# A change to a kernel

A Trainium2 kernel in raw Bass. Each change is traced through the code before it is run; then its result is given, and at the end why.

## The inputs

The reference program's inputs, by name, type and shape:

~~~text
L0_attn_x: float32 [4, 512, 128]
L0_attn_qkv_w: float32 [384, 128]
L0_attn_qkv_b: float32 [384]
L0_attn_proj_w: float32 [128, 128]
L0_attn_proj_b: float32 [128]
L0_ffn_w_gate: int32 [384, 128]
L0_ffn_w_up: int32 [384, 128]
L0_ffn_w_down: int32 [128, 384]
L1_attn_Wq: float32 [128, 128]
L1_attn_bq: float32 [128]
L1_attn_Wk: float32 [128, 128]
L1_attn_bk: float32 [128]
L1_attn_Wv: float32 [128, 128]
L1_attn_bv: float32 [128]
L1_attn_Wo: float32 [128, 128]
L1_attn_bo: float32 [128]
L1_attn_src_blocks: int32 [3]
L1_attn_tgt_blocks: int32 [3]
L1_ffn_gate_w: float32 [8, 128]
L1_ffn_gate_proj_w: float32 [8, 256, 128]
L1_ffn_up_proj_w: float32 [8, 256, 128]
L1_ffn_down_proj_w: float32 [8, 128, 256]
~~~

## The kernel

This version passes the check below. Parts that the changes do not touch are left out, as marked.

~~~python
from contextlib import ExitStack
import concourse.bass as bass
from concourse import mybir
F32 = mybir.dt.float32
BF16 = mybir.dt.bfloat16
I32 = mybir.dt.int32
ALU = mybir.AluOpType
ACT = mybir.ActivationFunctionType
AX_X = mybir.AxisListType.X
P = 128
EPS = 1e-5
MASKED = -1e30
def build(nc, x, wq, wk, wv, bq, bk, bv, wo, bo, wg_T, wu_T, wd_T, src_blocks, tgt_blocks, router_T, eg_T, eu_T,
          ed_T, out):
    B, S, D = x.shape
    H, HD = 16, 8
    NT = S // P
    U = 2 * B
    HID = wg_T.shape[1]
    HB = HID // P
    E, EH = eg_T.shape[1], eg_T.shape[2]
# ... lines 22 to 38 left out
    with ExitStack() as ctx:
        def sb(name, shape, dt=F32):
            return ctx.enter_context(nc.sbuf_tensor(name, shape, dt))
        def sem(name):
            return ctx.enter_context(nc.semaphore(name))
# ... lines 44 to 61 left out
        w_router = sb("w_router", [P, E])
# ... lines 63 to 80 left out
        xnT = [sb(f"xnT{i}", [P, S]) for i in range(4)]
# ... lines 82 to 95 left out
        th = sb("th", [P, 2, S])
        h_all = sb("h_all", [P, 2 * EB * PLACES])
        h0_T = h_all[:, 0:HB * S].rearrange("p (i t) -> p i t", t=S)
        h1_T = h_all[:].rearrange("p (n i t) -> p n i t", n=2, i=EB)
        places = [sb(f"places{i}", [P, JE, D]) for i in range(2)]
        meta = sb("meta", [P, E, JE, 2])
        places_T = [sb(f"places_T{i}", [P, PLACES]) for i in range(2)]
        y_sb = [sb(f"y_sb{i}", [P, JE, D]) for i in range(2)]
        zero_f = sb("zero_f", [P, ROW])
        empty = sb("empty", [P, E * JE, 2])
        warm = sb("warm", [P, NT])
        neg_one = sb("neg_one", [P, NT])
        before = sb("before", [P, E, E], BF16)
        lg_top = sb("lg_top", [P, NT])
        r_t = sb("r_t", [P, NT, E])
        r_e = sb("r_e", [P, NT, E])
        r_z = sb("r_z", [P, NT, E // 2])
        r_p = sb("r_p", [P, NT, E])
        ahead = sb("ahead", [P, NT, E, E])
        beaten = sb("beaten", [P, 2, NT, E, E], BF16)
        oh = sb("oh", [P, NT, 2, E], BF16)
        top_p = sb("top_p", [P, NT, 2, E])
        top_s = sb("top_s", [P, 2, NT])
        top_w = sb("top_w", [P, NT, 2])
        rk = sb("rk", [P, NT, 2 * E])
        ranks = sb("ranks", [P, 2, NT, 2 * E])
        carry = sb("carry", [P, NT + 1, 2 * E])
        place_base = sb("place_base", [P, NT, 2, E])
        dest_0 = sb("dest_0", [P, NT, 2])
        dump_0 = sb("dump_0", [P, NT, 2])
        sel = sb("sel", [P, 2, NT, 2, E])
        pl = sb("pl", [P, 8, NT, 2])
        place_i = sb("place_i", [P, B, NT, 2], I32)
        ps = ctx.enter_context(nc.psum_tensor("ps", [P, 8, 512], F32))
# ... lines 130 to 135 stand in the diff
        emptied = sem("emptied")
        empty_ready = sem("empty_ready")
        loaded = sem("loaded")
        x_loaded = [sem(f"x_loaded{b}") for b in range(B)]
        zeros = sem("zeros")
        consts = sem("consts")
        rows_set = sem("rows_set")
        cleared = sem("cleared")
        warmed = sem("warmed")
        first_ready = sem("first_ready")
        ready = sem("ready")
        pool_setup = sem("pool_setup")
        mask_in = sem("mask_in")
        mask_links = sem("mask_links")
        mask_ready = sem("mask_ready")
        mask_rows = sem("mask_rows")
        v_bias_ps = sem("v_bias_ps")
        v_bias_added = sem("v_bias_added")
        stats_done = sem("stats_done")
        mv_ready = sem("mv_ready")
        rstd_ready = sem("rstd_ready")
        xn_ready = sem("xn_ready")
        xnT_ps = sem("xnT_ps")
        xnT_ready = sem("xnT_ready")
        qk_ps = sem("qk_ps")
        qk_f_ready = sem("qk_f_ready")
        rest_ready = sem("rest_ready")
        part_ready = sem("part_ready")
        z_written = sem("z_written")
        first_rows = sem("first_rows")
        qk_rows = [sem(f"qk_rows{i}") for i in range(3)]
        v_ps = sem("v_ps")
        v_read = sem("v_read")
        max_ps = sem("max_ps")
# ... lines 170 to 173 left out
        mT_ready = sem("mT_ready")
        m_rows = [sem(f"m_rows{i}") for i in range(2)]
        st_ps = sem("st_ps")
        exp_done = sem("exp_done")
# ... lines 178 to 186 left out
        unit_done = sem("unit_done")
# ... lines 188 to 205 left out
        logit_ps = sem("logit_ps")
        lg_max = sem("lg_max")
        lg_ready = sem("lg_ready")
# ... lines 209 to 214 left out
        SLOTS_U = 16
# ... lines 216 to 219 left out
        def layer(u):
            return u // B
        def seq(u):
            return u % B
# ... lines 224 to 229 left out
        def reads_of(u):
            return 16 * sum(4 if layer(v) == 0 else 32 for v in range(u % 3, u + 1, 3))
# ... lines 232 to 245 left out
        def expert_work_at(u, slot):
# ... lines 247 to 249 left out
            if u == U - 1:
                a = 2 * (SLOTS_U - EXPERTS_FROM) + 3 * slot
# ... lines 252 to 254 left out
        for u in range(U):
            for slot in range(SLOTS_U):
                for jj in range(2):
                    taken.append(("score", 2 * (SLOTS_U * u + slot) + jj))
# ... lines 259 to 266 left out
        def take_pair(pe, kind, n):
            i = turn[kind, n]
            if i >= 3:
                before, m = taken[i - 3]
                left = {"score": exp_done, "max": max_read, "gate0": h_ready[0], "gate1": h_ready[1],
# ... lines 272 to 274 left out
        def across(pair, a, z):
            return ps[:, 2 * pair:2 * pair + 2, :].rearrange("p k n -> p (k n)")[:, a:z]
# ... lines 277 to 301 left out
        def load_results(sp, b):
            if b == 0:
                sp.wait_ge(y_sent[0], 16 * JE * (E // 2))
                sp.wait_ge(y_sent[1], 16 * JE * (E // 2))
                sp.wait_ge(pv_done, SLOTS_U * (U - 1))
# ... lines 307 to 323 left out
        def operand_reads_0(sp, p):
            sp.wait_ge(z_written, 16 * Z_WRITES * (p + 1))
            if p >= 3:
                sp.wait_ge(exp_done, 32 * (p - 2))
# ... lines 328 to 339 left out
        def operand_reads_1(sp, p, half):
            if half == 0:
                sp.wait_ge(z_written, 16 * Z_WRITES * (p + 1))
                sp.wait_ge(exp_done, 32 * (p - 2))
# ... lines 344 to 353 left out
        def max_rows(sp, u, a):
            sp.wait_ge(mT_ready, 2 * u + a + 1)
# ... lines 356 to 359 left out
        def sync_unit(sp, u):
# ... lines 361 to 368 left out
            if p < U:
                operand_writes(sp, p, 0)
                operand_writes(sp, p, 1)
                if layer(p) == 0:
# ... lines 373 to 376 left out
                for e in range(4, 7):
                    load_places(sp, e)
            if n < U:
                max_rows(sp, n, 0)
            if u == U - 2:
                load_places(sp, 7)
            if p < U and layer(p) == 1:
                operand_reads_1(sp, p, 1)
            if u == 0:
                empty_places(sp)
        def deviation(pool, p):
            pool.wait_ge(mv_ready, p + 1)
            pool.tensor_tensor(var_eps[:], mv[:, :, 1], eps_t[:], ALU.add).then_inc(rstd_ready, 1)
            pool.wait_ge(rstd_ready, 2 * p + 1)
            if p >= 1:
                pool.wait_ge(xn_ready, p)
            pool.tensor_tensor(rstd[:], var_eps[:], neg_half[:], ALU.pow).then_inc(rstd_ready, 1)
        def normalize(eng, p):
            eng.wait_ge(rstd_ready, 2 * p + 2)
            if p >= 2:
                eng.wait_ge(xnT_ps, p - 1)
            if p >= B + 2:
                eng.wait_ge(scattered, 16 * 2 * NT * (p - 1 - B))
            for t in range(NT):
                last = eng.tensor_scalar(xe[p % 2][:, t, 0, 0:D], xs[p][:, t, :], mv[:, t, 0:1], rstd[:, t:t + 1],
                                         ALU.subtract, ALU.mult)
            last.then_inc(xn_ready, 1)
        def second_rows(pool, p):
            pool.wait_ge(xn_ready, p + 1)
            pool.tensor_copy(xe[p % 2][:, :, 1, 0:D], xe[p % 2][:, :, 0, 0:D]).then_inc(xn_twice, 1)
        def scatter(pool, p, tiles, u, slot):
            b = seq(p)
            if b == 0 and tiles[0] == 0:
                pool.wait_ge(emptied, N_EMPTIED)
# ... lines 411 to 417 stand in the diff
        def send_results(pool, e):
            if e == 0:
                pool.wait_ge(meta_in, 16 * E)
            pool.wait_ge(y_copied, e + 1)
            for j in range(JE):
                pool.indirect_dma_start(out=y_tokens[:], out_offset=bass.IndirectOffsetOnAxis(
                    ap=meta[:].bitcast(I32)[:, e, j, 0:1], axis=0), in_=y_sb[e % 2][:, j, :],
                    in_offset=None).then_inc(y_sent[e % 2], 16)
        def parts(eng, p, side):
            base, k = 6 * p + 3 * side, 2 * p + side
            f = qk_f[:, side, :]
            eng.wait_ge(qk_f_ready, k + 1)
            if p >= 1:
                eng.wait_ge(z_written, 16 * Z_WRITES * p)
            eng.tensor_copy(part[0][:, side, :], f).then_inc(part_ready, 1)
            eng.wait_ge(part_ready, base + 1)
            eng.tensor_tensor(f, f, part[0][:, side, :], ALU.subtract).then_inc(rest_ready, 1)
            eng.wait_ge(rest_ready, k + 1)
            eng.tensor_copy(part[1][:, side, :], f).then_inc(part_ready, 1)
            eng.wait_ge(part_ready, base + 2)
            eng.tensor_tensor(part[2][:, side, :], f, part[1][:, side, :], ALU.subtract).then_inc(part_ready, 1)
        def split_max(pool, u, a):
            bt = 2 * u + a
            m, r = (v[:, a].rearrange("p t (h j) -> p t h j", h=2) for v in (mx, mr))
            q = mp[:, a]
            pool.wait_ge(max_read, PAIRS_U // 2 * (bt + 1))
            if bt >= 2:
                pool.wait_ge(mT_ps, bt - 1)
            pool.tensor_copy(q[:, :, :, 0, :], m).then_inc(m_chain, 1)
            pool.wait_ge(m_chain, 3 * bt + 1)
            pool.tensor_tensor(r, m, q[:, :, :, 0, :], ALU.subtract).then_inc(m_chain, 1)
            pool.wait_ge(m_chain, 3 * bt + 2)
            pool.tensor_copy(q[:, :, :, 1, :], r).then_inc(m_chain, 1)
            pool.wait_ge(m_chain, 3 * bt + 3)
            pool.tensor_tensor(q[:, :, :, 2, :], r, q[:, :, :, 1, :], ALU.subtract).then_inc(m_split, 1)
        def residual_base(pool, u):
            L = layer(u)
            if L == 1:
                pool.wait_ge(unit_done, u - B + 1)
# ... lines 457 to 475 left out
        def choose_experts(pool, u, chain):
            b = seq(u)
# ... lines 478 to 496 left out
            chain.step(pool.tensor_tensor(top_s[:, 0], top_p[:, :, 0, 0], top_p[:, :, 1, 0], ALU.add))
            chain.step(pool.tensor_scalar(top_s[:, 1], top_s[:, 0], 1e-9, None, ALU.add))
            chain.step(pool.tensor_tensor(top_s[:, 0], top_s[:, 1], neg_one[:], ALU.pow))
            chain.step(pool.tensor_tensor(top_w[:], top_p[:, :, :, 0],
                                          top_s[:, 0].unsqueeze(2).to_broadcast([P, NT, 2]), ALU.mult))
        def places_of(pool, u, chain):
            b = seq(u)
            pool.wait_ge(rank_read, b + 1)
            for t in range(NT):
                chain.step(pool.tensor_tensor(carry[:, t + 1, :], carry[:, t, :], ranks[:, 1, t, :], ALU.add))
            chain.step(pool.tensor_tensor(rk[:], ranks[:, 0], carry[:, 0:NT, :], ALU.add))
            rk4 = rk[:].rearrange("p t (k e) -> p t k e", e=E)
            pool.tensor_copy(carry[:, 0, :], carry[:, NT, :])
            pool.tensor_tensor(sel[:, 1], place_base[:], oh[:], ALU.mult)
            chain.step(pool.tensor_tensor(sel[:, 0], rk4, oh[:], ALU.mult))
            both = sel[:].rearrange("p i t k e -> p (i t k) e")
            fold(pool, chain, both, both, ALU.add)
            my, base = sel[:, 0, :, :, 0], sel[:, 1, :, :, 0]
            keep, place, dump = (pl[:, i] for i in range(3))
            pool.tensor_scalar(keep, my, float(CAP), None, ALU.is_le)
            pool.tensor_scalar(dump, dump_0[:], float(b * S), None, ALU.add)
            if b >= 2:
                pool.wait_ge(scattered, 16 * 2 * NT * (b - 1))
            pool.tensor_scalar(xe[u % 2][:].bitcast(I32)[:, :, :, D], dest_0[:], float(b * S), None, ALU.add)
            chain.step(pool.tensor_tensor(place, my, base, ALU.add))
            pool.tensor_tensor(xe[u % 2][:, :, :, D + 1], top_w[:], keep, ALU.mult)
            chain.step(pool.tensor_tensor(pl[:, 3], place, dump, ALU.subtract))
            chain.step(pool.tensor_tensor(pl[:, 4], pl[:, 3], keep, ALU.mult))
            chain.step(pool.tensor_tensor(pl[:, 5], pl[:, 4], dump, ALU.add))
            pool.tensor_copy(place_i[:, b], pl[:, 5]).then_inc(place_ready, 1)
        def pool_unit(pool, u, route, masks):
            n, p, f = u + 1, u + 2, u + 3
            spread = n < U - 1 and layer(n) == 1
            if u == U - 1:
# ... lines 531 to 537 stand in the diff
                empty_setup_pool(pool)
            if u == 1:
                pool.wait_ge(loaded, N_LOAD)
# ... lines 541 to 572 stand in the diff
                last = pe.transpose(ps[:, bank, t * P:(t + 1) * P], xe[p % 2][:, t, 0, 0:D], ident[:])
            last.then_inc(xnT_ps, 1)
        def qk_mm(pe, p, side, bank):
            pe.wait_ge(xnT_ready, p + 1)
            w = (w_q, w_k)[side][layer(p)]
            pe.matmul(ps[:, bank, :], w[:], xnT[p % 4][:], start=True, stop=True).then_inc(qk_ps, 1)
        def v_mms(pe, p, bank):
            if layer(p) == 0:
                for t in range(NT):
                    tok = slice(t * P, (t + 1) * P)
                    last = pe.matmul(ps[:, bank, tok], xnT[p % 4][:, tok], w_v[0][:], start=True, stop=True)
            else:
                for h in range(H):
                    for c4 in range(4):
                        last = pe.matmul(ps[32 * c4:32 * c4 + 32, bank, 32 * h:32 * h + 32],
                                         xnT[p % 4][:, 32 * h:32 * h + 32], w_v[1][:, 32 * c4:32 * c4 + 32],
                                         start=True, stop=True)
            last.then_inc(v_ps, 1)
        def value_bias(pe):
            pe.wait_ge(proj_loaded, 16 * 3)
            pe.matmul(ps[:, PV_BANK, 0:D], b_v0[:].to_broadcast([P, P]), w_proj[0][:], start=True, stop=True).then_inc(
                v_bias_ps, 1)
        def max_mms(pe, q):
            u, m = q // PAIRS_U, q % PAIRS_U
            s, qt, jj = m // 8, m % 8 // 2, m % 2
            if m == 0:
                if u == 0:
                    pe.wait_ge(first_rows, 16 * 4)
                else:
                    pe.wait_ge(qk_rows[u % 3], reads_of(u))
                if B <= u < B + 3:
                    pe.wait_ge(mask_rows, 32 * (u - B + 1))
            if q == PAIRS_U // 2:
                pe.wait_ge(qk_rows[0], reads_of(0))
            pair = take_pair(pe, "max", q)
            rows = PROD_ROWS if layer(u) == 0 else M_ROW
            for half in range(2):
                mm = pe.matmul(ps[:, 2 * pair + half, :], rows_of(QO[u % 3], half, 2 * s + jj, rows, (qt, qt + 1)),
                               rows_of(KO[u % 3], half, 2 * s + jj, rows, (0, NT)), start=True, stop=True)
            mm.then_inc(max_ps, 1)
        def max_transposes(pe, u, a):
            pe.wait_ge(m_split, 2 * u + a + 1)
            for t in range(NT):
                last = pe.transpose(ps_bf(SIDE)[0:24, t * P:(t + 1) * P],
                                    mp[:, a, t].rearrange("p h i j -> p (h i j)"), ident_bf[:])
            last.then_inc(mT_ps, 1)
        def score_mms(pe, u, slot, jj):
            s, k = slot // 4, slot % 4
            pair = take_pair(pe, "score", 2 * (SLOTS_U * u + slot) + jj)
            for half in range(2):
                mm = pe.matmul(ps[:, 2 * pair + half, :],
# ... lines 624 to 626 left out
        def value_mms(pe, t):
            u, slot = t // SLOTS_U, t % SLOTS_U
            s, k = slot // 4, slot % 4
            pe.wait_ge(exp_done, 2 * t + 2)
            if slot == 0:
                pe.wait_ge(v_read, u + 1)
# ... lines 633 to 636 left out
            for g in range(4):
                last = pe.matmul(ps[32 * g:32 * g + 32, PV_BANK, :], Vp[u % 2][:, k, head(s, g), :],
                                 PT[:, (2 * t + g % 2) % 4, g // 2, :],
                                 start=(s % 2 == 0 and k == 0), stop=(s % 2 == 1 and k == NT - 1))
            last.then_inc(pv_done, 1)
        def out_transposes(pe, u, a):
            pe.wait_ge(o_copied, 2 * u + a + 1)
            for t in range(NT):
                last = pe.transpose(ps[:, SIDE, t * P:(t + 1) * P], o_sb[:, a, t * P:(t + 1) * P], ident[:])
            last.then_inc(oT_ps, 1)
        def normalized_transposes(pe, u):
            pe.wait_ge(on_ready, 2 * u + 2)
            for t in range(NT):
                last = pe.transpose(ps[:, SIDE, t * P:(t + 1) * P], o_nat[:, t, :], ident[:])
            last.then_inc(onT_ps, 1)
        def gate_up_0(pe, g):
# ... lines 653 to 656 left out
            pe.matmul(ps[:, 2 * pair, :], wg[:, cols], xnT[u % 4][:], start=True, stop=True).then_inc(gate_ps[0], 1)
            pe.matmul(ps[:, 2 * pair + 1, :], wu[:, cols], xnT[u % 4][:], start=True, stop=True).then_inc(up_ps[0], 1)
        def places_mms(pe, e):
            pe.wait_ge(places_in[e % 2], 16 * (e // 2 + 1))
            pair = take_pair(pe, "places", e)
            for j in range(JE):
                last = pe.transpose(across(pair, j * P, (j + 1) * P), places[e % 2][:, j, :], ident[:])
            last.then_inc(places_ps, 1)
        def gate_up_1(pe, g):
            e, i, c = g // 4, g % 4 // 2, g % 2
            pe.wait_ge(loaded, N_LOAD)
            pe.wait_ge(places_ready, e + 1)
            pair = take_pair(pe, "gate1", g)
            cols, x_T = slice(i * P, (i + 1) * P), places_T[e % 2][:, c * HALF:(c + 1) * HALF]
            pe.matmul(ps[:, 2 * pair, 0:HALF], eg[:, e, cols], x_T, start=True, stop=True).then_inc(gate_ps[1], 1)
            pe.matmul(ps[:, 2 * pair + 1, 0:HALF], eu[:, e, cols], x_T, start=True, stop=True).then_inc(up_ps[1], 1)
        def expert_out(pe, e):
            pe.wait_ge(h_ready[1], 4 * (e + 1))
            pair = take_pair(pe, "expert", e)
            for j in range(JE):
                for i in range(EB):
                    last = pe.matmul(across(pair, j * P, (j + 1) * P), h1_T[:, e % 2, i, j * P:(j + 1) * P],
                                     ed[:, e, i, :], start=(i == 0), stop=(i == EB - 1))
            last.then_inc(expert_ps, 1)
        def out_mms(pe, u, tiles):
            L = layer(u)
            if tiles[0] == 0:
                pe.wait_ge(onT_ready, u + 1)
                if L == 0:
                    pe.wait_ge(h_ready[0], HB * (u + 1))
            for t in tiles:
                tok = slice(t * P, (t + 1) * P)
                last = pe.matmul(ps[:, SIDE, tok], o_T[:, tok], w_proj[L][:], start=True, stop=(L == 1))
                if L == 0:
                    for i in range(HB):
                        last = pe.matmul(ps[:, SIDE, tok], h0_T[:, i, tok], wd[:, i, :], start=False,
                                         stop=(i == HB - 1))
            if tiles[-1] == NT - 1:
# ... lines 695 to 701 stand in the diff
            pe.wait_ge(oh_ready, 2 * (seq(u) + 1))
            oh2 = oh[:].rearrange("p t k e -> p (t k e)")
            n_oh = NT * 2 * E
            pe.matmul(ps[:, SIDE, 0:n_oh], tri[:], oh2, start=True, stop=True)
            pe.matmul(ps[:, SIDE, n_oh:2 * n_oh], ones_bf[:], oh2, start=True, stop=True).then_inc(rank_ps, 1)
        def side_mms(pe, u, slot):
            w, n, p, f = u - 1, u + 1, u + 2, u + 3
# ... lines 709 to 714 stand in the diff
            if slot == 2 and p < U:
                if u >= 1:
                    pe.wait_ge(on_ready, 2 * w + 2)
                qk_mm(pe, p, 0, SIDE)
            if slot == 3 and u >= 1:
                if p < U:
                    pe.wait_ge(qk_f_ready, 2 * p + 1)
                normalized_transposes(pe, w)
            if slot == 4 and p < U:
                pe.wait_ge(qk_f_ready, 2 * p + 1)
                pe.wait_ge(onT_ready, u)
                qk_mm(pe, p, 1, SIDE)
            if slot == 5:
                pe.wait_ge(onT_ready, u)
                if p < U:
# ... lines 730 to 763 stand in the diff
                if slot == 8:
                    pe.wait_ge(m_rows[1], 16 * M_DMAS * (u + 1))
                maxima = pairs_at(u, slot)
                score_mms(pe, u, slot, 0)
                if maxima:
# ... lines 769 to 777 stand in the diff
                if gate_at(u, slot) is not None:
                    gate_up_0(pe, gate_at(u, slot))
                for kind, n in expert_work_at(u, slot):
                    if kind == "places":
                        places_mms(pe, n)
                    elif kind == "gate1":
                        gate_up_1(pe, n)
                    else:
                        expert_out(pe, n)
                side_mms(pe, u, slot)
        def last_tensor(pe):
            u = U - 1
            value_mms(pe, SLOTS_U * U - 1)
            pe.wait_ge(on_ready, 2 * u + 1)
            out_transposes(pe, u, 1)
            normalized_transposes(pe, u)
            pe.wait_ge(onT_ready, u + 1)
            out_mms(pe, u, (0, 1, 2, 3))
        def xnT_copy(act, p, bank):
            act.wait_ge(xnT_ps, p + 1)
            act.copy(xnT[p % 4][:], ps[:, bank, :]).then_inc(xnT_ready, 1)
        def qk_copy(act, p, side, bank):
            act.wait_ge(qk_ps, 2 * p + side + 1)
            if p >= 1:
                act.wait_ge(part_ready, 6 * (p - 1) + 3 * side + 3)
            act.activation(qk_f[:, side, :], ps[:, bank, :], ACT.Identity,
                           bias=(b_q, b_k)[side][layer(p)][:]).then_inc(qk_f_ready, 1)
        def maxima_copy(act, u, a):
            act.wait_ge(mT_ps, 2 * u + a + 1)
            if u >= 1:
                act.wait_ge(m_rows[a], 16 * M_DMAS * u)
            act.copy(mT[:, a, :], ps_bf(SIDE)[0:24, 0:S]).then_inc(mT_ready, 1)
        def exponential(act, e):
            act.wait_ge(st_ps, e + 1)
# ... lines 812 to 814 left out
            act.activation(PT[:, e % 4], ps[:, 2 * pair:2 * pair + 2, :], ACT.Exp).then_inc(exp_done, 1)
        def output_copy(act, u, a):
            act.wait_ge(pv_done, SLOTS_U * u + 8 * (a + 1))
            if u >= 1:
                act.wait_ge(oT_ps, 2 * (u - 1) + a + 1)
            act.copy(o_sb[:, a, :], ps[:, PV_BANK, :]).then_inc(o_copied, 1)
        def half_tanh(act, L, g):
# ... lines 822 to 827 left out
            act.activation(th[:, g % 2, 0:n], ps[:, 2 * pair_of(f"gate{L}", g), 0:n], ACT.Tanh, scale=0.5).then_inc(
# ... lines 829 to 834 left out
        def result_copy(act, e):
# ... lines 836 to 839 left out
                act.wait_ge(y_sent[e % 2], 16 * JE * (e // 2))
            for j in range(JE):
                last = act.activation(y_sb[e % 2][:, j, :], across(pair_of("expert", e), j * P, (j + 1) * P),
                                      ACT.Copy, scale=meta[:, e, j, 1:2])
            last.then_inc(y_copied, 1)
        def onT_copy(act, u):
            act.wait_ge(onT_ps, u + 1)
            if u >= 1:
                act.wait_ge(y_ps, u)
            if layer(u) == 0:
                act.copy(o_T[:], ps[:, SIDE, :]).then_inc(onT_ready, 1)
            else:
                act.copy(o_T[:].rearrange("p (t c) -> p c t", c=H),
                         ps[:, SIDE, :].rearrange("p (c t) -> p c t", c=H)).then_inc(onT_ready, 1)
        def logits_exp(act, u):
            act.wait_ge(lg_ready, seq(u) + 1)
            act.activation(r_e[:], r_t[:], ACT.Exp).then_inc(rexp_done, 1)
        def ranks_copy(act, u):
            act.wait_ge(rank_ps, seq(u) + 1)
            if seq(u) > 0:
                act.wait_ge(place_ready, seq(u))
            act.copy(ranks[:].rearrange("p i t k -> p (i t k)"), ps[:, SIDE, 0:4 * NT * E]).then_inc(rank_read, 1)
        def scalar_unit(act, u):
            w, n, p, f = u - 1, u + 1, u + 2, u + 3
            for slot in range(SLOTS_U):
                t = SLOTS_U * u + slot
                exponential(act, 2 * t)
                if slot == 2 and u == 0:
                    xnT_copy(act, 2, SIDE)
                if slot == 3 and p < U:
                    qk_copy(act, p, 0, SIDE)
                if slot == 4 and u >= 1:
                    onT_copy(act, w)
                if slot == 5 and p < U:
# ... lines 874 to 891 stand in the diff
                for kind, m in expert_work_at(u, slot):
                    if kind == "places":
                        places_copy(act, m)
                    elif kind == "gate1":
                        half_tanh(act, 1, m)
                    else:
                        result_copy(act, m)
        def last_scalar(act):
            output_copy(act, U - 1, 1)
            onT_copy(act, U - 1)
        def statistics(dve, p):
            if p < B:
                dve.wait_ge(x_loaded[p], 16)
            else:
                dve.wait_ge(unit_done, p - B + 1)
            for t in range(NT):
                last = dve.bn_stats(stats[:, t, :], xs[p][:, t, :])
            last.then_inc(stats_done, 1)
            dve.wait_ge(stats_done, p + 1)
            if p >= 1:
                dve.wait_ge(xn_ready, p)
            for t in range(NT):
                last = dve.bn_aggr(mv[:, t, :], stats[:, t, :])
            last.then_inc(mv_ready, 1)
        def read_v(dve, p, bank):
            dve.wait_ge(v_ps, p + 1)
            if p >= 2:
                dve.wait_ge(pv_done, SLOTS_U * (p - 1))
            if p == 0:
                dve.wait_ge(cleared, N_CLEARED)
            for c in range(2):
                cols = slice(HD * c, HD * c + HD)
                if layer(p) == 0:
                    src = ps[:, bank, :].rearrange("p (n c jd) -> p c n jd", c=2, jd=2 * HD)[:, c].rearrange(
                        "p n (j d) -> p n j d", d=HD)
                    dst = Vp[p % 2][:].rearrange("p t (n c j) f -> p c (t n) j f", c=2, j=2)[:, c, :, :, cols]
                    last = dve.tensor_copy(dst, src)
                else:
                    src = ps[:, bank, :].rearrange("p (n c j k d) -> p c k n j d", n=4, c=2, j=2, k=NT)[:, c]
                    dst = Vp[p % 2][:].rearrange("p k (n c j) f -> p c k n j f", c=2, j=2)[:, c, :, :, :, cols]
                    bias = b_v1[:].rearrange("p (k d) -> p k d", d=HD)
                    for k in range(NT):
                        last = dve.tensor_tensor(dst[:, k], src[:, k], bias[:, k].unsqueeze(1).unsqueeze(1).to_broadcast(
                            [P, 4, 2, HD]), ALU.add)
            last.then_inc(v_read, 1)
        def add_value_bias(dve):
            dve.wait_ge(v_bias_ps, 1)
            dve.tensor_tensor(b_proj[0][:], ps[:, PV_BANK, 0:D], b_proj[0][:], ALU.add).then_inc(v_bias_added, 1)
        def read_max(dve, q):
# ... lines 941 to 948 left out
            dve.tensor_reduce(mx[:, a, qt, col:col + 5:4], ps[:, 2 * pair:2 * pair + 2, :], AX_X, ALU.max,
                              negate=True).then_inc(max_read, 1)
        def normalize_out(dve, u, a):
            dve.wait_ge(oT_ps, 2 * u + a + 1)
            oT = ps[:, SIDE, :].rearrange("p (n f) -> p n f", f=32)
# ... lines 954 to 957 left out
            for c in range(2):
# ... lines 959 to 961 left out
                last = dve.tensor_tensor(dst, src, den.unsqueeze(3).to_broadcast([P, NT, 4, HD]), ALU.mult)
            last.then_inc(on_ready, 1)
        def gated(dve, L, g):
            n, bank = S if L == 0 else HALF, 2 * pair_of(f"gate{L}", g)
            t = th[:, g % 2, 0:n]
            dve.wait_ge(tanh_done[L], g + 1)
            dve.scalar_tensor_tensor(out=t, in0=t, scalar=1.0, in1=ps[:, bank, 0:n], op0=ALU.add,
                                     op1=ALU.mult).then_inc(gate_done[L], 1)
            dve.wait_ge(gate_done[L], g + 1)
            dve.wait_ge(up_ps[L], g + 1)
            if L == 0:
                if g % HB == 0 and g > 0:
                    dve.wait_ge(y_ps, g // HB)
                dst = h0_T[:, g % HB, :]
            else:
                e = g // 4
                if g == 0:
                    dve.wait_ge(y_ps, B)
                if g % 4 == 0 and e >= 2:
                    dve.wait_ge(expert_ps, e - 1)
                dst = h1_T[:, e % 2, g % 4 // 2, g % 2 * HALF:(g % 2 + 1) * HALF]
            dve.scalar_tensor_tensor(out=dst, in0=t, scalar=0.5, in1=ps[:, bank + 1, 0:n], op0=ALU.mult,
                                     op1=ALU.mult).then_inc(h_ready[L], 1)
        def residual(dve, u):
            dve.wait_ge(y_ps, u + 1)
            dve.wait_ge(base_ready, u + 1)
            dve.tensor_tensor(out_tile(u)[:], ps[:, SIDE, :].rearrange("p (t d) -> p t d", d=D), out_tile(u)[:],
                              ALU.add).then_inc(unit_done, 1)
        def add_results(dve, b):
            tile = out_tile(B + b)
            dve.wait_ge(y_in[b], 32)
            dve.wait_ge(unit_done, B + b + 1)
            dve.tensor_tensor(tile[:], tile[:], results_of(b)[:, 0], ALU.add).then_inc(first_added, 1)
            dve.wait_ge(first_added, b + 1)
            dve.tensor_tensor(tile[:], tile[:], results_of(b)[:, 1], ALU.add).then_inc(result, 1)
# ... lines 997 to 1003 stand in the diff
                dve.wait_ge(rexp_done, b)
            dve.tensor_tensor(r_t[:], logits, lg_top[:].unsqueeze(2).to_broadcast([P, NT, E]), ALU.subtract).then_inc(
                lg_ready, 1)
        def vector_unit(dve, u):
            w, n, f = u - 1, u + 1, u + 3
            for slot in range(SLOTS_U):
                maxima = pairs_at(u, slot)
                if maxima:
# ... lines 1012 to 1029 stand in the diff
                    if kind == "gate1":
                        gated(dve, 1, m)
        def last_vector(dve):
            normalize_out(dve, U - 1, 1)
            for b in range(B - 1):
                add_results(dve, b)
            residual(dve, U - 1)
            add_results(dve, B - 1)
        first_loads = [(w_q[0][:], wq[0]), (w_k[0][:], wk[0]), (b_q[0][:], bq[0][:, None]), (b_k[0][:], bk[0][:, None]),
                       (w_v[0][:], wv[0])]
        proj_loads = [(b_v0[:], bv[0][:, None]), (w_proj[0][:], wo[0]),
                      (b_proj[0][:], bo[0][None, :].to_broadcast([P, D]))]
        ffn_loads = [(wg[:].bitcast(I32), wg_T), (wu[:].bitcast(I32), wu_T), (wd[:].bitcast(I32), wd_T.rearrange("(b p) d -> p b d", p=P))]
        loads = [(st_i[:, 0, :], src_blocks[None, :].to_broadcast([NB, NSRC])),
                 (st_i[:, 1, :], tgt_blocks[None, :].to_broadcast([NB, NSRC])),
                 (w_q[1][:], wq[1]), (w_k[1][:], wk[1]), (b_q[1][:], bq[1][:, None]), (b_k[1][:], bk[1][:, None]),
                 (w_v[1][:], wv[1]),
                 *((b_v1[32 * c:32 * c + 32], bv[1][None, 32 * c:32 * c + 32].to_broadcast([32, 32])) for c in range(4)),
                 (w_proj[1][:], wo[1]), (b_proj[1][:], bo[1][None, :].to_broadcast([P, D])),
                 (w_router[:], router_T), (eg[:], eg_T), (eu[:], eu_T),
                 (ed[:], ed_T.rearrange("e (b p) d -> p e b d", p=P))]
        N_LOAD, N_FIRST = 16 * len(loads), 16 * len(first_loads)
        def load_x(sp, b):
            sp.dma_start(xs[b][:], x[b].rearrange("(t p) d -> p t d", p=P)).then_inc(x_loaded[b], 16)
        def first_setup_pool(pool):
            pool.memset(eps_t[:], EPS).then_inc(zeros, 1)
            pool.memset(neg_half[:], -0.5).then_inc(zeros, 1)
            pool.wait_ge(zeros, 2)
            for n, t in enumerate((ident, ident_bf)):
                pool.memset(t[:], 0.0).then_inc(consts, 1)
                pool.wait_ge(consts, 2 * n + 1)
                pool.affine_select(out=t[:], in_=t[:], compare_op=ALU.not_equal, fill=1.0, base=0,
                                   pattern=[[-1, P]], channel_multiplier=1).then_inc(consts, 1)
        def rows_setup_pool(pool):
# ... lines 1064 to 1106 left out
        def dequantize(pool):
            pool.wait_ge(ffn_loaded, 16 * len(ffn_loads))
            for n_w, f in enumerate((wg, wu, wd)):
                pool.tensor_copy(f[:], f[:].bitcast(I32)).then_inc(pool_setup, 1)
                pool.wait_ge(pool_setup, n_w + 2)
                last = pool.tensor_scalar(f[:], f[:], 1.0 / 127.0, None, ALU.mult)
            last.then_inc(ready, 1)
# ... lines 1114 to 1179 left out
        def _(pool):
# ... lines 1181 to 1193 left out
            route, masks = Chain(pool, route_links), Chain(pool, mask_links)
            for u in range(U):
                pool_unit(pool, u, route, masks)
# ... lines 1197 to 1199 left out
        def _(dve):
# ... lines 1201 to 1207 left out
            read_v(dve, 0, 5)
# ... lines 1209 to 1220 left out
        def _(act):
            act.wait_ge(zeros, 1)
            act.activation(warm[:], eps_t[:], ACT.Exp).then_inc(warmed, 1)
            xnT_copy(act, 0, SIDE)
            qk_copy(act, 0, 0, PV_BANK)
            qk_copy(act, 0, 1, 4)
            xnT_copy(act, 1, SIDE)
            qk_copy(act, 1, 0, SIDE)
            qk_copy(act, 1, 1, SIDE)
# ... lines 1230 to 1234 left out
        def _(pe):
            pe.wait_ge(consts, N_IDENT)
            xnT_mms(pe, 0, SIDE)
# ... lines 1238 to 1240 left out
            v_mms(pe, 0, 5)
            xnT_mms(pe, 1, SIDE)
            qk_mm(pe, 1, 0, SIDE)
            pe.wait_ge(v_read, 1)
# ... lines 1245 to 1247 left out
            qk_mm(pe, 1, 1, SIDE)
# ... lines 1249 to 1261 left out
            pe.wait_ge(mT_ready, 1)
# ... lines 1263 to 1306 left out
~~~

## The check

Each version is built for the chip and then run in the instruction-level simulator with its race detector on. The run must end, and the outputs must be finite and agree with the reference within bounds. A version can fail by a data race, a semaphore race, a deadlock, NaN or inf, wrong values, a read of memory that it has not written, or a refusal by the build. The simulator fills memory that was never written with NaN and refuses most reads of bytes that still belong to an earlier tile. The race detector takes semaphore waits and drains, with what follows from them, as order. Queue order serves between TensorE's matmuls and transposes, except in the row-tile case below; on another engine it does not order a compute instruction's write after an earlier compute instruction's read, whatever the distance. It also counts as data races, when nothing orders them, two engines on one PSUM bank and 32-partition quadrant, reads included; two matmuls from different row tiles of one tiling mode into one bank and quadrant; and two Pool instructions in which different Q7 cores both read or both write the same 16 partitions, the cores being counted from each operand's start partition. A wait on an engine's compute instruction covers its earlier compute instructions. Most reads of SBUF or PSUM bytes last written under another tensor's name are refused, padding included.

## Change 1, to the kernel above

~~~diff
--- before.py
+++ after.py
@@ -130,6 +130,7 @@
         def ps_bf(bank):
             return ps[:, bank, :].bitcast(BF16)
         PV_BANK, SIDE = 6, 7
+        LOGITS = 256
         first_loaded = sem("first_loaded")
         proj_loaded = sem("proj_loaded")
         ffn_loaded = sem("ffn_loaded")
@@ -411,7 +412,7 @@
             pool.wait_ge(place_ready, b + 1)
             pool.wait_ge(xn_twice, b + 1)
             for i, (t, k) in enumerate((t, k) for t in tiles for k in range(2)):
-                pool.wait_ge(exp_done, 2 * (SLOTS_U * u + slot + i) + 1)
+                pool.wait_ge(exp_done, 2 * (SLOTS_U * u + slot) + i + 1)
                 pool.indirect_dma_start(out=x_places[:], out_offset=bass.IndirectOffsetOnAxis(
                     ap=place_i[:, b, t, k:k + 1], axis=0), in_=xe[p % 2][:, t, k, :],
                     in_offset=None).then_inc(scattered, 16)
@@ -531,7 +532,7 @@
                 send_results(pool, 1)
                 send_results(pool, 2)
             if spread:
-                scatter(pool, n, (0, 1), u, 0)
+                scatter(pool, n, (0, 1), u, 2)
             split_max(pool, u, 1)
             if u == 0:
                 dequantize(pool)
@@ -541,32 +542,31 @@
                 pool.wait_ge(consts, N_CONST)
                 scale_q(pool, 1).then_inc(ready, 1)
                 mask_table(pool, masks)
+            if spread:
+                scatter(pool, n, (2,), u, 5)
             if p < U:
                 parts(pool, p, 0)
-                if spread:
-                    scatter(pool, n, (2,), u, 5)
+            if spread:
+                scatter(pool, n, (3,), u, 6)
+            if p < U:
                 parts(pool, p, 1)
-                if spread:
-                    scatter(pool, n, (3,), u, 7)
             if f < U:
                 deviation(pool, f)
                 normalize(pool, f)
-            if p < U and layer(p) == 1:
-                places_of(pool, p, route)
             if n < U:
                 residual_base(pool, n)
             if f < U and layer(f) == 1:
                 second_rows(pool, f)
             if u == U - 2:
                 send_results(pool, 0)
-            if p == U - 1:
-                scatter(pool, p, (0,), u, 10)
             if n < U:
                 split_max(pool, n, 0)
+            if p < U and layer(p) == 1:
+                places_of(pool, p, route)
             if f < U and layer(f) == 1:
                 choose_experts(pool, f, route)
             if p == U - 1:
-                scatter(pool, p, (1, 2, 3), u, 12)
+                scatter(pool, p, range(NT), u, 12)
         def xnT_mms(pe, p, bank):
             pe.wait_ge(xn_ready, p + 1)
             for t in range(NT):
@@ -695,7 +695,7 @@
                 last.then_inc(y_ps, 1)
         def router_mms(pe, u):
             for t in range(NT):
-                last = pe.matmul(ps[:, SIDE, t * E:(t + 1) * E], xnT[u % 4][:, t * P:(t + 1) * P], w_router[:],
+                last = pe.matmul(ps[:, SIDE, LOGITS + t * E:LOGITS + (t + 1) * E], xnT[u % 4][:, t * P:(t + 1) * P], w_router[:],
                                  start=True, stop=True)
             last.then_inc(logit_ps, 1)
         def rank_mms(pe, u):
@@ -709,6 +709,7 @@
             if slot == 1:
                 pe.wait_ge(mT_ready, 2 * u + 1)
                 if u >= 1:
+                    pe.wait_ge(v_read, u + 1)
                     out_transposes(pe, w, 1)
                 else:
                     xnT_mms(pe, 2, SIDE)
@@ -730,34 +731,33 @@
                     pe.wait_ge(qk_f_ready, 2 * p + 2)
                 max_transposes(pe, u, 1)
             if slot == 6 and u >= 1:
-                out_mms(pe, w, (2, 3))
-            if slot == 7 and p < U and layer(p) == 1:
+                pe.wait_ge(mT_ready, 2 * u + 2)
+                out_mms(pe, w, (0,))
+            if slot == 7 and u >= 1:
+                out_mms(pe, w, (2,))
+            if slot == 9 and p < U and layer(p) == 1:
                 pe.wait_ge(unit_done, u)
                 rank_mms(pe, p)
-            if slot == 8 and n < U:
-                pe.wait_ge(mT_ready, 2 * u + 2)
+            if slot == 10:
                 pe.wait_ge(unit_done, u)
                 if p < U and layer(p) == 1:
                     pe.wait_ge(rank_read, seq(p) + 1)
-                v_mms(pe, n, SIDE)
-            if slot == 10:
-                pe.wait_ge(unit_done, u)
-                if n < U:
-                    pe.wait_ge(v_read, n + 1)
                 out_transposes(pe, u, 0)
-            if slot == 11 and f < U:
+            if slot == 12 and f < U:
                 pe.wait_ge(on_ready, 2 * u + 1)
                 xnT_mms(pe, f, SIDE)
-            if slot == 12 and f < U and layer(f) == 1:
-                pe.wait_ge(xnT_ready, f + 1)
-                router_mms(pe, f)
             if slot == 13 and n < U:
                 pe.wait_ge(on_ready, 2 * u + 1)
                 if f < U:
                     pe.wait_ge(xnT_ready, f + 1)
-                    if layer(f) == 1:
-                        pe.wait_ge(lg_ready, seq(f) + 1)
                 max_transposes(pe, n, 0)
+                if f < U and layer(f) == 1:
+                    router_mms(pe, f)
+            if slot == 14 and n < U:
+                pe.wait_ge(mT_ready, 2 * n + 1)
+                if f < U and layer(f) == 1:
+                    pe.wait_ge(lg_ready, seq(f) + 1)
+                v_mms(pe, n, SIDE)
         def tensor_unit(pe, u):
             pe.wait_ge(m_rows[0], 16 * M_DMAS * (u + 1))
             for slot in range(SLOTS_U):
@@ -769,9 +769,10 @@
                     max_mms(pe, maxima[0])
                 if u > 0 or slot > 0:
                     value_mms(pe, SLOTS_U * u + slot - 1)
-                if slot == 6 and u >= 1:
-                    pe.wait_ge(mT_ready, 2 * u + 2)
-                    out_mms(pe, u - 1, (0, 1))
+                if slot == 7 and u >= 1:
+                    out_mms(pe, u - 1, (1,))
+                if slot == 8 and u >= 1:
+                    out_mms(pe, u - 1, (3,))
                 score_mms(pe, u, slot, 1)
                 if maxima:
                     max_mms(pe, maxima[1])
@@ -874,18 +875,18 @@
                     qk_copy(act, p, 1, SIDE)
                 if slot == 6:
                     maxima_copy(act, u, 1)
-                if slot == 12 and f < U:
+                if slot == 13 and f < U:
                     xnT_copy(act, f, SIDE)
                 if slot == 14 and n < U:
                     maxima_copy(act, n, 0)
-                if slot == 8 and p < U and layer(p) == 1:
+                if slot == 10 and p < U and layer(p) == 1:
                     ranks_copy(act, p)
                 exponential(act, 2 * t + 1)
                 if slot == 0 and u >= 1:
                     output_copy(act, w, 1)
                 if slot == 8:
                     output_copy(act, u, 0)
-                if slot == 14 and f < U and layer(f) == 1:
+                if slot == 15 and f < U and layer(f) == 1:
                     logits_exp(act, f)
                 if gate_at(u, slot) is not None:
                     half_tanh(act, 0, gate_at(u, slot))
@@ -997,7 +998,7 @@
         def read_logits(dve, u):
             b = seq(u)
             dve.wait_ge(logit_ps, b + 1)
-            logits = ps[:, SIDE, 0:NT * E].rearrange("p (t e) -> p t e", e=E)
+            logits = ps[:, SIDE, LOGITS:LOGITS + NT * E].rearrange("p (t e) -> p t e", e=E)
             dve.tensor_reduce(lg_top[:], logits, AX_X, ALU.max).then_inc(lg_max, 1)
             dve.wait_ge(lg_max, b + 1)
             if b > 0:
@@ -1012,18 +1013,18 @@
                     read_max(dve, maxima[0])
                 if slot == 2 and u >= 1:
                     normalize_out(dve, w, 1)
-                if slot == 7 and u >= 1:
-                    residual(dve, w)
-                if slot == 8 and f < U:
+                if slot == 9 and f < U:
                     statistics(dve, f)
-                if slot == 9 and n < U:
+                if slot == 15 and n < U:
                     read_v(dve, n, SIDE)
                 if slot == 11:
                     normalize_out(dve, u, 0)
-                if slot == 13 and f < U and layer(f) == 1:
+                if slot == 14 and f < U and layer(f) == 1:
                     read_logits(dve, f)
                 if maxima:
                     read_max(dve, maxima[1])
+                if slot == 8 and u >= 1:
+                    residual(dve, w)
                 if gate_at(u, slot) is not None:
                     gated(dve, 0, gate_at(u, slot))
                 for kind, m in expert_work_at(u, slot):
~~~

### Trace

1. Hunks in order.
- `LOGITS = 256`, a column offset in bank SIDE (7).
- `scatter`: the `exp_done` threshold now counts in half slots.
- `pool_unit`: scatters move to slots 2, 5, 6 and 12. `places_of` moves behind `split_max(pool, n, 0)`. The separate slot 10 scatter goes.
- `router_mms` writes columns 256 to 287 of bank 7 (with `NT` = 4, E = 8).
- `side_mms`: `v_read` wait at slot 1, `out_mms` cut into single tiles over slots 6 to 8, `rank_mms` to slot 9, `out_transposes` stays at slot 10, `xnT_mms` to 12. At slot 13 come `max_transposes` and then `router_mms`; `v_mms` goes to 14.
- `tensor_unit`: tiles 1 and 3 in mid-slot at 7 and 8.
- `scalar_unit`: `xnT_copy` to 13, `ranks_copy` to 10, `logits_exp` to 15.
- `read_logits` reads the offset columns.
- `vector_unit`: `residual` to the end of slot 8, `statistics` to 9, `read_v` to 15, `read_logits` to 14.

2. Could the new scatter thresholds stall Pool? For `(0, 1), u, 2`, i runs 0 to 3, so the waits are `exp_done` 32u+5 to 32u+8, the last being the second exponential of slot 3. `split_max(pool, u, 1)` follows and is first needed by `max_transposes(pe, u, 1)` at PE slot 5. Slots 0 to 3 need nothing from it. For `(2,), u, 5` the waits are 32u+11 and 32u+12 (slot 5); for `(3,), u, 6`, 32u+13 and 32u+14 (slot 6). The final call reaches 32u+32 at slot 15 of unit U-3, after all other Pool work of that unit. No cycle appears.

3. Does the later `places_of` starve anything? It waits `rank_read` b+1, which ACT gives at slot 10, and PE issues `rank_mms` at slot 9 after `oh_ready` from `choose_experts` one unit earlier. ACT's `place_ready` wait for seq > 0 is met by the previous unit's Pool tail. The scatter of n runs in the next Pool unit, behind it. Closed.

4. Is the split `out_mms` sound? PE order is tile 0 (slot 6 side), 1 (slot 7 mid), 2 (slot 7 side), 3 (slot 8 mid). `tiles[0] == 0` takes the `onT_ready` and `h_ready` waits on the first, and `tiles[-1] == NT - 1` increments `y_ps` on tile 3 only. Before tile 0 stands `wait_ge(mT_ready, 2 * u + 2)`, so ACT's read of the transposed maxima is over. Other mid-slot work goes to the ring pairs or to PV_BANK. Each tile's group completes within its call, so no other tile's first matmul can clear its bits while it accumulates. DVE `residual` waits `y_ps` and sits late in slot 8; PE waits `unit_done, u` at slots 9 and 10. Closed.

5. Middle of the unit in bank 7. Slot 9 `rank_mms` is read by `ranks_copy` at ACT slot 10; PE slot 10 waits `rank_read` before `out_transposes`. DVE slot 11 gives `on_ready` 2u+1, and PE slot 12 waits for it before `xnT_mms`. ACT slot 13 copies, and PE slot 13 waits `xnT_ready, f + 1` before `max_transposes`. Each handover has its wait.

6. Slot 13 now issues two things with no wait between them: `max_transposes(pe, n, 0)` fills bf16 columns 0 to 511 of partitions 0 to 23 (bytes 0 to 1023 of the bank), then `router_mms` writes bytes 1024 to 1151 on all 128 partitions. The bytes are disjoint. Data survives a start flag, since the Trainium skill's PSUM page says only bits are cleared, and neither result is accumulated onto.

7. Can ACT's `maxima_copy(act, n, 0)` run while `router_mms` writes the same bank and quadrant 0? Its own wait is `mT_ps` 2n+1, given before the router matmuls. However, ACT's slot 14 begins with `exponential(act, 2 * t)`, which waits `st_ps` 2(16u+14)+1. PE increments that in `score_mms` of slot 14, behind all of slot 13. A wait on an engine's compute instruction covers its earlier compute instructions, so the router writes are done. Closed.

8. What orders the two readers? After slot 13, ACT runs `act.copy(mT[:, a, :], ps_bf(SIDE)[0:24, 0:S])`, reading bank 7 quadrant 0. DVE runs `dve.tensor_reduce(lg_top[:], logits, ...)`, reading bank 7 on all four quadrants, then the subtraction, which reads it again.
- DVE waits `logit_ps, b + 1`, then `lg_max`, then `rexp_done, b` if b > 0. That last is the previous sequence's exponential, a unit earlier. None of these comes from ACT's slot 14 copy.
- ACT waits `st_ps`, `pv_done`, `mT_ps` and `m_rows[0]`. None needs `lg_max` or `lg_ready` of this unit.

9. Could the ring of score and maximum pairs order them indirectly? `read_max(dve, maxima[0])` may precede `read_logits` at slot 14. `take_pair` looks back three takes. If every slot has maxima, the slot 14 maximum looks back to slot 13's second score, hence to exponential 2(16u+13)+1, which comes before ACT's slot 14 copy. If slot 14 has none, the DVE has even less to wait for. In the other direction, the slot 14 score can rest only on earlier reads of the ring, before DVE's `read_logits`. PE's waits on `mT_ready, 2 * n + 1` and `lg_ready` at slot 14 put `v_mms` after both readers, but do nothing between them.

10. Do disjoint columns help? The Trainium skill's PSUM page counts any two engines on one bank and 32-partition quadrant, a ScalarE read with a VectorE read included, with disjoint columns no excuse. The old order had `wait_ge(lg_ready, seq(f) + 1)` before `max_transposes(pe, n, 0)`; that separated the readers, and here it stands only before `v_mms`. The condition `f < U and layer(f) == 1` first holds at u = B-3 and holds again in each unit up to U-4.

11. Remaining place: `read_v` at slot 15 follows `v_mms` by `v_ps`, and PE slot 1 of the next unit waits `v_read, u + 1`. First use in `value_mms` waits `v_read` too. Closed.

12. Weighing: no deadlock and no value fault emerges. The unordered pair of reads in bank 7, quadrant 0, `maxima_copy` against `read_logits`, remains on every schedule, and the check counts reads as conflicts. The forecast is a race report on PSUM.

Verdict before the run: it fails with a data race (chance of passing: 6 in 100).

### Result

The version failed with a data race.

~~~text
PsumBankConflict: PSUM bank conflict (core 0): DVE READ(ps) and the earlier Activation READ(ps) both use PSUM bank 7, partitions 0-31, and nothing orders them: the earlier instruction is Activation instruction #90 and engine DVE is only synchronized with Activation instructions through #88.
Prior Instruction I-2911 : ACT TensorCopy wait:S[m_rows0]>=64 out=[dt.bfloat16@mT_set:[[1024, 24], [1, 512]]] in=[dt.bfloat16@ps_set+7168:[[8192, 24], [1, 512]]]  update:S[mT_ready]++1
Current Instruction I-1897 : DVE TensorReduce wait:S[logit_ps]>=1 out=[dt.float32@lg_top_set:[[4, 128], [1, 4]]] in=[dt.float32@ps_set+3840:[[4096, 128], [8, 4], [1, 8]]] op=AluOpType.max axis=AxisListType.X  update:S[lg_max]++1
~~~

## Trying a fix

Steps 8 to 10 found this fault. The DVE reduce of `lg_top` waits only `logit_ps` (1), while Activation #90, the bank 7 copy into `mT`, increments `mT_ready`; DVE has seen Activation only through #88. DVE must wait for that copy's own count before its first logits read.

~~~diff
--- before.py
+++ after.py
@@ -1021,4 +1021,5 @@
                     normalize_out(dve, u, 0)
                 if slot == 14 and f < U and layer(f) == 1:
+                    dve.wait_ge(mT_ready, 2 * n + 1)
                     read_logits(dve, f)
                 if maxima:
~~~

`maxima_copy(act, n, 0)` raises `mT_ready` to exactly 2n+1, so both logits reads follow it; the next increment comes from the same engine in the next unit. The copy needs slot 13 transposes and the first score of slot 14, neither of which should need `read_logits`, so no cycle is expected. `lg_ready` still holds back `v_mms`. The main risk is a later fault, in the layer 1 units, that the early stop hid. Chance of passing: 84 in 100.

The patched version passed the check.

The pass confirms that the `mT_ready` wait orders the copy before both logits reads and the check found no second fault; the patched version was not run on a chip. It cures the fault and gives up the overlap of the two readers; DVE's later work stands behind the wait too. "DVE must wait" is too strong: `wait_ge(lg_ready, seq(f) + 1)` before `max_transposes`, with `router_mms` ahead of it and `read_logits` back at slot 13, would also order them, but would undo that reordering. With `read_logits` left at slot 14, any `read_max(dve, maxima[0])` there would wait for a maximum that PE issues only after that wait.

## Why change 1 failed

The deciding rule, in the check and on the Trainium skill's PSUM page, is that two engines on one bank and quadrant need an order, reads included. Before the change, `wait_ge(lg_ready, seq(f) + 1)` stood before `max_transposes(pe, n, 0)`. A chip is exposed too: that page measured such reads colliding, with error 1004 and wrong data. Whether these two would overlap there was not run.

The trace in hindsight. Steps 8 and 10 decided it and hold. The thresholds 32u+5 to 32u+8, 32u+11 to 32u+14 and 32u+32, the bytes 1024 to 1151, and the look-back of three takes all recount.

Step 3 is loose where it says "The scatter of n runs in the next Pool unit": `places_of` prepares p, which is the n of the next unit, while this unit's n is scattered before it.

Step 7 relies on `score_mms` raising `st_ps`, which is in left-out lines, and step 9 takes the order of pairs partly from left-out lines. The first result settles the doubt in step 9: the ring gave no indirect order. The other closures (scatter thresholds, `places_of`, `out_mms`) were not settled by the first run, which stopped at the conflict; the patched version keeps those lines and passed.

To carry over. When two results are packed into disjoint columns of one PSUM bank and a wait moves behind both writes, list the engine that reads each and look for an order between those readers, direct or through another engine: reads by ScalarE and VectorE in one bank and quadrant need an order as well.
